# A change to a kernel

A Trainium2 kernel in raw Bass. Each change is traced through the code before it is run; then its result is given, and at the end why.

## The inputs

The reference program's inputs, by name, type and shape:

~~~text
x: float32 [64, 128, 128]
ctx_512: float32 [64, 120, 64]
L0_xattn_Wq: float32 [128, 128]
L0_xattn_Wkv: float32 [256, 64]
L0_xattn_Wo: float32 [128, 128]
L0_ffn_Wr: float32 [8, 128]
L0_ffn_br: float32 [8]
L0_ffn_W1: float32 [8, 512, 128]
L0_ffn_b1: float32 [8, 512]
L0_ffn_W2: float32 [8, 128, 512]
L0_ffn_b2: float32 [8, 128]
L1_xattn_ln1_g: float32 [128]
L1_xattn_ln1_b: float32 [128]
L1_xattn_ln2_g: float32 [128]
L1_xattn_ln2_b: float32 [128]
L1_xattn_a1_wq: float32 [16, 128, 32]
L1_xattn_a1_wk: float32 [16, 128, 32]
L1_xattn_a1_wv: float32 [16, 128, 32]
L1_xattn_a1_li1_w: float32 [512, 128]
L1_xattn_a1_li1_b: float32 [128]
L1_xattn_a1_lnx_g: float32 [128]
L1_xattn_a1_lnx_b: float32 [128]
L1_xattn_a1_lny_g: float32 [128]
L1_xattn_a1_lny_b: float32 [128]
L1_xattn_a1_ln3_g: float32 [128]
L1_xattn_a1_ln3_b: float32 [128]
L1_xattn_a1_li2_w: float32 [128, 512]
L1_xattn_a1_li2_b: float32 [512]
L1_xattn_a1_li3_w: float32 [512, 128]
L1_xattn_a1_li3_b: float32 [128]
L1_xattn_a2_wq: float32 [16, 128, 32]
L1_xattn_a2_wk: float32 [16, 64, 32]
L1_xattn_a2_wv: float32 [16, 64, 32]
L1_xattn_a2_li1_w: float32 [512, 128]
L1_xattn_a2_li1_b: float32 [128]
L1_xattn_a2_lnx_g: float32 [128]
L1_xattn_a2_lnx_b: float32 [128]
L1_xattn_a2_lny_g: float32 [64]
L1_xattn_a2_lny_b: float32 [64]
L1_xattn_a2_ln3_g: float32 [128]
L1_xattn_a2_ln3_b: float32 [128]
L1_xattn_a2_li2_w: float32 [128, 512]
L1_xattn_a2_li2_b: float32 [512]
L1_xattn_a2_li3_w: float32 [512, 128]
L1_xattn_a2_li3_b: float32 [128]
L1_ffn_router_w: float32 [128, 64]
L1_ffn_w1: float32 [64, 128, 128]
L1_ffn_w2: float32 [64, 64, 128]
~~~

## The kernel

This version passes the check below. Parts that the changes do not touch are left out, as marked.

~~~python
import concourse.bass as bass
from concourse import mybir
from contextlib import ExitStack
F32 = mybir.dt.float32
BF16 = mybir.dt.bfloat16
I32 = mybir.dt.int32
U32 = mybir.dt.uint32
ALU = mybir.AluOpType
ACT = mybir.ActivationFunctionType
AX = mybir.AxisListType
P = 128
TOK = 128
CTX = 120
LAT = 64
HEADS = 16
NG = 4
D0 = 8
# ... lines 18 to 23 stand in the diff
class Unit:
    def __init__(self, base, i, per, r):
        self.base, self.i, self.per, self.r = base, i, per, r
# ... lines 27 to 30 left out
def build_program(nc, t, out, NB=64):
# ... lines 32 to 45 left out
    with ctx:
        def sb(name, shape, dt=F32):
            return ctx.enter_context(nc.sbuf_tensor(name, shape, dt))
        def sem(name):
            return ctx.enter_context(nc.semaphore(name))
# ... lines 51 to 59 left out
        cst = sb("cst", [P, CST_WIDTH])
        cst_i = sb("cst_i", [P, CSTI_WIDTH], I32)
        ident = cst[:, 0:128]
        ones32 = cst[:, 128:160]
        iota64 = cst[:, 160:224]
        slot0 = cst[:, 224:232]
        kmask = cst[:, 232:236]
# ... lines 67 to 72 stand in the diff
        ltri = sb("ltri", [P, P], BF16)
        onesb = sb("onesb", [P, P], BF16)
        zeros = sb("zeros", [P, P])
        wqT0 = sb("wqT0", [P, P])
        wkvT0 = sb("wkvT0", [LAT, 2 * P])
        woT0 = sb("woT0", [P, P])
# ... lines 79 to 87 stand in the diff
        qT = sb("qT", [P, 2, 512])
        kT = sb("kT", [P, 512])
        kbd = sb("kbd", [P, NG, 512])
        vS = sb("vS", [P, 2, 512])
# ... lines 92 to 95 left out
        den = sb("den", [P, 2, HEADS])
        rd = sb("rd", [P, HEADS])
        rdx = sb("rdx", [P, 512])
        rS = sb("rS", [P, 512])
        oT = sb("oT", [P, 2, 512])
# ... lines 101 to 107 stand in the diff
        shared = sb("shared", [P, 1024])
        xxb = shared[:, 0:512].rearrange("p (u d) -> p u d", d=P)
# ... lines 110 to 117 left out
        z3T = sb("z3T", [P, P])
        xnS = sb("xnS", [P, 2, P])
        xnT = sb("xnT", [P, P])
# ... lines 121 to 161 left out
        etile, stile, btile = (rS[0:1, at:at + TILES0] for at in (0, P, 2 * P))
        etile_i = sb("etile_i", [1, TILES0], I32)
        base_i = sb("base_i", [1, TILES0], I32)
        kT2 = pTm
        pTb = kbd
# ... lines 167 to 173 stand in the diff
        cb = [vS[:, 0, :], vS[:, 1, :], oT[:, 0, :], oT[:, 1, :]]
        poS = pT[:, 0, :].rearrange("p (b d) -> p b d", d=P)
# ... lines 176 to 180 left out
        core = ctx.enter_context(nc.psum_tensor("core", [P, 4, 512], F32))
        bank = [core[:, i, :] for i in range(4)]
        bank += [ctx.enter_context(nc.psum_tensor(f"bank{i}", [P, 512], F32)) for i in range(4, 8)]
        sbank, tbank = bank[0:2], bank[2:4]
        obank, dbank = bank[4], bank[5]
        m0, m1 = bank[6], bank[7]
        s_const = sem("s_const")
        s_load0 = sem("s_load0")
        s_load = sem("s_load")
        s_x = [sem("s_x_first"), sem("s_x_rest")]
        s_ffnw = sem("s_ffnw")
# ... lines 192 to 199 stand in the diff
        s_max = sem("s_max")
        s_exp = sem("s_exp")
# ... lines 202 to 206 left out
        s_r = sem("s_r")
        s_rs = sem("s_rs")
# ... lines 209 to 215 stand in the diff
        s_cvar, s_crstd = sem("s_cvar"), sem("s_crstd")
        s_z, s_c = sem("s_z"), sem("s_c")
        s_ht = sem("s_ht")
        s_zT = sem("s_zT")
        s_qps, s_kps, s_vps = sem("s_qps"), sem("s_kps"), sem("s_vps")
# ... lines 221 to 226 left out
        s_z3, s_z3t, s_z3T = sem("s_z3"), sem("s_z3t"), sem("s_z3T")
# ... lines 228 to 231 left out
        s_xn, s_xnt, s_xnT = sem("s_xn"), sem("s_xnt"), sem("s_xnT")
# ... lines 233 to 263 left out
        N_LOADS = 2 * 17
        FIRST = min(8, NB // 2)
        NINIT = -(-(SLOTS0 // P) // P) + 2
        class Work:
# ... lines 268 to 274 left out
            def n(self, each, k=0):
                return self.i * (self.per * each) + ((self.base + self.off) * each + k)
            def l(self, each, k=0):
                return self.i * (self.per * each) + (self.off * each + k)
            def b(self, each, k=0):
                return self.i * (2 * each) + (self.first * each + k)
            def gb(self, each, k=0):
                return self.i * (2 * each) + ((self.base + self.first) * each + k)
# ... lines 283 to 297 left out
        def pipeline_b(eng, half):
# ... lines 299 to 302 left out
            def fixed(p):
                def at(d):
                    q = p + d
                    if 2 <= q < 2 * NB - 2:
                        return seq(0, q + 2)
                    ends = {-2: (0, 0, 0), 0: (1, 1, 0), 2 * NB - 1: (2 * NB - 2, NB - 2, 1),
                            2 * NB + 1: (2 * NB - 1, NB - 1, 1)}
                    return Work(0, 4, *ends[q], NB) if q in ends else None
# ... lines 311 to 336 left out
        def _(sp):
            x_v = t["x"].rearrange("b s d -> s b d")
            c_v = t["ctx"].rearrange("b s d -> s b d")
            sp.dma_start(cst[:, :], t["cst"]).then_inc(s_const, 16)
# ... lines 341 to 351 left out
            def load_layer1():
                for a in range(2):
                    for n, dst in (("wq", wq), ("wk", wk), ("wv", wv), ("li1", li1), ("li2", li2),
                                   ("li3", li3), ("b2c", b2c)):
                        rows = LAT if (a == 1 and n in ("wk", "wv")) else P
                        sp.dma_start(dst[a][0:rows, :], t[f"{n}{a}"]).then_inc(s_load, 16)
                    for n, dst in (("li1b", li1b), ("li3b", li3b), ("g_ln", g_ln), ("b_ln", b_ln)):
                        sp.dma_start(dst[a][:, :], t[f"{n}{a}"].partition_broadcast(P)).then_inc(s_load, 16)
                    for k, n in enumerate(("lnxg", "lnxb", "lnyg", "lnyb", "ln3g", "ln3b")):
                        rows = LAT if (a == 1 and n.startswith("lny")) else P
                        sp.dma_start(cols[0:rows, a, k:k + 1], t[f"{n}{a}"]).then_inc(s_load, 16)
            def start_lists():
# ... lines 364 to 367 left out
                for at in range(0, rows, P):
                    n = min(P, rows - at)
                    sp.dma_start(list0_rows[at:at + n, :], padlist0[0:n, :]).then_inc(s_init, 16)
# ... lines 371 to 381 left out
            def store_xn(v, dst):
                sp.wait_ge(s_xn, v.gb(1, 1))
# ... lines 384 to 386 left out
            def spread_keys(h):
                w = 4 * h.T
                for g in range(NG):
                    if g == 0:
                        sp.wait_ge(s_k, h.n(1, 1))
# ... lines 392 to 397 left out
            def half_a(at):
# ... lines 399 to 402 left out
                if at(0):
                    sp.dma_start(c_rows[at(0).batch], zeros4).then_inc(s_c0, 16)
# ... lines 405 to 410 left out
            def tile_ids(i, k, more):
                at = sp.value_load(base_i[0:1, bass.ds(i * RING + k, 1)], min_val=0,
# ... lines 413 to 416 left out
                sp.dma_start(ids[:, k:k + 1], list0_d[bass.ds(at, P), :]).then_inc(s_ids[k], 16)
# ... lines 418 to 475 left out
        def _(pe):
            mm, tr = nc.tensor.matmul, nc.tensor.transpose
            def scores(u, g):
                s, T = u.slot, u.T
                if g == 0:
                    pe.wait_ge(s_q, u.n(1, 1))
# ... lines 482 to 507 left out
            def values(u, g):
                s, T = u.slot, u.T
                pe.wait_ge(s_pt[g % 2], u.n(2, g // 2 + 1))
                if g == 0:
                    pe.wait_ge(s_v, u.n(1, 1))
                    if positive(n := u.n(1, 0)):
                        pe.wait_ge(s_oT, n)
                if u.base == 0:
                    for j in range(4):
                        last = mm(obank[32 * j:32 * j + 32, 0:P],
                                  vS[0:T, s, (4 * g + j) * 32:(4 * g + j + 1) * 32],
                                  pT[0:T, g % 2, j * P:(j + 1) * P], start=(g == 0), stop=(g == 3))
                else:
                    w = pT
                    if u.a == 0:
                        w = pTm
                        pe.wait_ge(s_ptm, u.b(4, g + 1))
                    for c in range(4):
                        last = mm(obank[32 * c:32 * c + 32, g * P:(g + 1) * P],
                                  vS[0:T, s, (4 * c + g) * 32:(4 * c + g + 1) * 32],
                                  w[0:T, g % 2, c * P:(c + 1) * P], start=True, stop=True)
                last.then_inc(s_pv, 1)
# ... lines 530 to 537 left out
            def router_transpose(v, b):
                pe.wait_ge(s_xn, v.gb(1, 1))
                tr(b[:, 0:P], xnS[:, v.bs, :], ident).then_inc(s_xnt, 1)
            def router_logits(v, b, w, n):
                pe.wait_ge(s_xnT, v.gb(1, 1))
                mm(b[:, 0:n], xnT[:, :], w[:, :], start=True, stop=True).then_inc(s_lgps, 1)
            def router_counts(v, b, n):
                pe.wait_ge(s_mask, v.gb(1, 1))
# ... lines 546 to 551 left out
            def inputs_T(h):
                if h.base == 0:
                    pe.wait_ge(s_c, h.n(1, 1))
                elif h.a:
                    pe.wait_ge(s_c, h.gb(1, 1))
                pe.wait_ge(s_z, h.n(1, 1))
                last = tr(m0[:, 0:P], zS[:, :], ident)
                if h.base == 0 or h.a:
                    last = tr(m0[0:LAT, P:P + CTX], cS[:, :], ident[0:CTX, 0:CTX])
                last.then_inc(s_ht, 1)
            def half_a(at):
                u, t, t2, t3, h, h2 = at(0), at(-1), at(-2), at(-3), at(1), at(2)
# ... lines 564 to 566 left out
                if h:
                    pe.wait_ge(s_zT, h.n(1, 1))
# ... lines 569 to 589 left out
                if t:
                    pe.wait_ge(s_oT, t.n(1, 1))
                    if h:
                        pe.wait_ge(s_zT, h.n(1, 1))
# ... lines 594 to 597 left out
                if t3:
                    if h:
                        pe.wait_ge(s_v, h.n(1, 1))
# ... lines 601 to 606 left out
                if h2:
                    if t:
                        pe.wait_ge(s_nvar, t.n(1, 1))
                    inputs_T(h2)
                if u:
                    values(u, 2)
# ... lines 613 to 628 stand in the diff
                k, i = u.r % RING, u.i + u.r // RING
                pe.wait_ge(s_g[k], u.base * 2 + i * 16 + 16)
                if positive(n := u.count(1, -1)):
                    pe.wait_ge(s_gT, n)
                tr(bank[q][:, 0:P], xg[:, k, :], ident).then_inc(s_gt, 1)
# ... lines 634 to 668 left out
            def end0(last):
                u = Unit(0, last, RING, RING - 1)
                out0(u.shift(-1), 0, expert(pe, last, RING - 2))
                hidden_t0(u, 1)
# ... lines 673 to 679 stand in the diff
                              start=True, stop=True)
                last.then_inc(done, 1)
            def score_rows(u):
                s, T = u.slot, u.T
                pe.wait_ge(s_q, u.n(1, 1))
                pe.wait_ge(s_k, u.n(1, 1))
                if positive(n := u.l(2, 0)):
                    pe.wait_ge(s_pexp, n)
                for c in range(4):
                    for g in range(NG):
                        r = slice(32 * g, 32 * g + 32)
                        last = mm(core[:, g, c * T:(c + 1) * T], qT[r, s, c * P:(c + 1) * P],
                                  kT2[r, s, c * T:(c + 1) * T], start=True, stop=True)
                last.then_inc(s_score, 1)
            def denominators(t):
# ... lines 695 to 703 stand in the diff
                pe.wait_ge(s_v, t.n(1, 1))
                if t.a == 0:
                    pe.wait_ge(s_pmask, t.b(2, 2))
                for g in range(NG):
                    w = pTb[:, g, :] if t.a else pTmb[g // 2][:, g % 2, :]
                    for c in range(4):
                        last = mm(obank[32 * c:32 * c + 32, g * P:(g + 1) * P],
                                  vS[0:T, s, (4 * c + g) * 32:(4 * c + g + 1) * 32],
                                  w[0:T, c * P:(c + 1) * P], start=True, stop=True)
                last.then_inc(s_val, 1)
            def score_columns(u):
                s, T = u.slot, u.T
                pe.wait_ge(s_nmT, u.l(1, 1))
                for c in range(4):
                    for g in range(NG):
                        r = slice(32 * g, 32 * g + 32)
                        mm(core[0:T, g, c * P:(c + 1) * P], kT2[r, s, c * T:(c + 1) * T],
                           qT[r, s, c * P:(c + 1) * P], start=(c == 0), stop=False,
                           skip_group_check=True)
                    for g in range(NG):
                        r = slice(32 * g, 32 * g + 32)
                        last = mm(core[0:T, g, c * P:(c + 1) * P], pick[r, c, 0:T], nmT[r, :],
# ... lines 726 to 741 stand in the diff
                    pe.wait_ge(s_z3, t2.l(1, 1))
                    tr(m1[:, 0:P], z3[:, :], ident).then_inc(s_z3t, 1)
# ... lines 744 to 754 stand in the diff
                    last.then_inc(s_li3, 1)
                if h:
                    pe.wait_ge(s_zT, h.n(1, 1))
# ... lines 758 to 766 stand in the diff
                if h:
                    if t:
                        pe.wait_ge(s_oTb, t.l(1, 1))
                    project(h, obank, wq[h.a], zT[:, :], TOK, s_qps)
# ... lines 771 to 782 stand in the diff
                    last.then_inc(s_li1, 1)
                if h:
                    pe.wait_ge(s_k, h.n(1, 1))
                    mm(dbank[0:h.T, :], y[:, :], wv[h.a][0:h.rk, :], start=True, stop=True)\
                        .then_inc(s_vps, 1)
                if t:
                    pe.wait_ge(s_xo, t.l(1, 1))
                if t4 and t4.a:
                    router_logits(t4, m0, rw1, E1)
                    pe.wait_ge(s_lg, t4.gb(1, 1))
# ... lines 793 to 800 stand in the diff
                pe.wait_ge(s_h, u.count(1, 1))
                pe.wait_ge(s_hT, u.count(1, -1))
                pe.nop(nofuse=True)
                tr(bank[4 + q][:, 0:P], glu[:, q, :], ident).then_inc(s_htr, 1)
# ... lines 805 to 834 left out
            def step_c(i, k):
# ... lines 836 to 841 left out
                tr(bank[q][0:E1, 0:P], poS[:, k, 0:E1], ident).then_inc(s_pot, 1)
# ... lines 843 to 853 left out
        def _(act):
            af = nc.scalar.activation
# ... lines 856 to 870 left out
            def pt_even(u, g):
# ... lines 872 to 874 left out
                af(pT[0:u.T, 0, :], tbank[0][0:u.T, :], ACT.Copy).then_inc(s_pt[0], 1)
            def copy_spread(t, width):
# ... lines 877 to 879 left out
                af(rS[:, 0:width], dbank[:, 0:width], ACT.Copy).then_inc(s_rs, 1)
            def inputs_T(h):
                act.wait_ge(s_ht, h.n(1, 1))
                if h.base == 0 or h.a:
                    af(cT[:, :], m0[0:LAT, P:P + CTX], ACT.Copy)
                af(zT[:, :], m0[:, 0:P], ACT.Copy).then_inc(s_zT, 1)
            def copy_xnT(v, b):
                act.wait_ge(s_xnt, v.gb(1, 1))
                af(xnT[:, :], b[:, 0:P], ACT.Copy).then_inc(s_xnT, 1)
            act.wait_ge(s_x[0], 32)
            def half_a(at):
                u, t, t2, h, h2 = at(0), at(-1), at(-2), at(1), at(2)
# ... lines 892 to 896 left out
                if h2:
                    if positive(n := h2.n(1, 0)):
                        act.wait_ge(s_ht, n)
                    act.nop(nofuse=True)
                    af(cS[:, :], ctx_sb[:, h2.batch, :], ACT.Copy).then_inc(s_c, 1)
# ... lines 902 to 908 left out
                if h2:
                    inputs_T(h2)
            pipeline_a(act, half_a, before_loop=lambda: act.wait_ge(s_x[1], 32))
            def relu(u, q):
                act.wait_ge(s_htr, u.count(1, 1))
                if positive(n := u.count(1, -1)):
                    act.wait_ge(s_yps, n)
# ... lines 916 to 958 stand in the diff
                    af(e4[:, :], v8[:, 0:TOPK], ACT.Exp, bias=nv0[:, :]).then_inc(s_el, 1)
                if t2:
                    act.wait_ge(s_li2, t2.l(1, 1))
                    for c in range(4):
# ... lines 963 to 968 stand in the diff
                act.wait_ge(s_h, u.count(1, -1))
                af(silu[:, q, 0:I1], bank[2 + q][:, 0:I1], ACT.Silu).then_inc(s_sil, 1)
            def last_slot(u, k, q):
                act.wait_ge(s_y, u.count(1, 1))
                af(ylast[96:128, k, :], bank[6 + q][96:128, 0:P], ACT.Copy).then_inc(s_yl, 1)
# ... lines 974 to 985 left out
            def step_c(i, k):
# ... lines 987 to 990 left out
                af(poS[:, k, 0:E1], pover[:, bass.ds(i * RC + k, 1), :].rearrange("p o e -> p (o e)"),
                   ACT.Copy).then_inc(s_po, 1)
# ... lines 993 to 995 left out
                af(poT[0:E1, k, :], bank[k % 2][0:E1, 0:P], ACT.Copy).then_inc(s_poT, 1)
# ... lines 997 to 1002 left out
        def _(pool):
# ... lines 1004 to 1054 left out
                def after(last):
                    for k in range(RING - LAG, RING):
                        scatter(Unit(base, last, RING, k), k, dst, idx)
# ... lines 1058 to 1063 left out
            def mask_pair(u, k):
                pool.wait_ge(s_pexp, u.l(2, k + 1))
                pool.nop(nofuse=True)
                if k == 0 and positive(n := u.l(1, 0)):
                    pool.wait_ge(s_val, n)
# ... lines 1069 to 1073 left out
            def half_b(at):
                u, t, t2, t3, t6, h2 = at(0), at(-1), at(-2), at(-3), at(-6), at(2)
# ... lines 1076 to 1086 left out
                if h2:
# ... lines 1088 to 1093 left out
                    if h2.a:
                        pool.wait_ge(s_cvar, h2.b(1, 1))
                        pool.nop(nofuse=True)
                        rstd(st_c, CTX).then_inc(s_crstd, 1)
                if t3 and t3.a:
                    pool.wait_ge(s_nvar, t3.gb(1, 1))
                    pool.nop(nofuse=True)
                    rstd(st_n).then_inc(s_nrstd, 1)
                if h2:
                    pool.wait_ge(s_xvar, h2.l(1, 1))
# ... lines 1104 to 1111 stand in the diff
                        pool.nop(nofuse=True)
                    g_.tensor_tensor(xxb[:, h2.ring, :], xx[:, :], li1b[h2.a][:, :], ALU.add)\
                        .then_inc(s_xxb, 1)
                if t6 and t6.a:
                    pool.wait_ge(s_dest, t6.gb(1, 1))
                    pool.nop(nofuse=True)
# ... lines 1118 to 1137 left out
            def step_c(i, k):
# ... lines 1139 to 1144 left out
                g_.tensor_tensor(csum2[:, k % 2, 0:256], cb[k][:, 0:256], cb[k][:, 256:512],
                                 ALU.add).then_inc(s_cs, 1)
# ... lines 1147 to 1152 left out
        def _(dve):
            v_ = nc.vector
            def after():
                dve.drain()
            def copy(o, i):
                return v_.tensor_copy(o, i)
# ... lines 1159 to 1178 left out
            def pt_odd(u, g):
# ... lines 1180 to 1182 left out
                copy(pT[0:u.T, 1, :], tbank[1][0:u.T, :]).then_inc(s_pt[1], 1)
            def denominators(u):
                dve.wait_ge(s_exp, u.n(4, 4))
                v_.reciprocal(rd[:, :], den[:, u.slot, :])
                after()
                if positive(n := u.n(1, 0)):
                    dve.wait_ge(s_r, n)
                if u.base == 0:
                    last = copy(rdx[:, 0:P].rearrange("p (j g x) -> p j g x", j=4, x=D0),
                                rd[:, :].rearrange("p (g j) -> p j g", j=4).unsqueeze(3)
                                .to_broadcast([P, 4, 4, D0]))
                else:
                    last = copy(rdx[:, :].rearrange("p (h x) -> p h x", x=D1),
                                rd[:, :].unsqueeze(2).to_broadcast([P, HEADS, D1]))
                last.then_inc(s_rd, 1)
            def finish_core(u, width):
                dve.wait_ge(s_rs, u.n(1, 1))
                dve.wait_ge(s_pv, u.n(4, 4))
                v_.tensor_tensor(oT[:, u.slot, 0:width], obank[:, 0:width], rS[:, 0:width],
                                 ALU.mult).then_inc(s_oT, 1)
            def bcast(col, n):
                return col.unsqueeze(2).to_broadcast([P, 4, n])
# ... lines 1205 to 1211 left out
            copy(ltri[:, :], xx[:, :]).then_inc(s_made, 1)
# ... lines 1213 to 1218 left out
            def project_a(h):
                s = h.slot
                dve.wait_ge(s_qps, h.n(1, 1))
                copy(qT[:, s, 0:P], m1[:, 0:P]).then_inc(s_q, 1)
                if positive(n := h.n(16, 0)):
                    dve.wait_ge(s_kd[3], n)
                v_.tensor_tensor(kT[:, 0:4 * CTX].rearrange("p (j t) -> p j t", j=4),
                                 m1[:, P:P + CTX].unsqueeze(1).to_broadcast([P, 4, CTX]),
                                 bcast(kmask, CTX), ALU.mult).then_inc(s_k, 1)
# ... lines 1228 to 1233 left out
                last.then_inc(s_v, 1)
# ... lines 1235 to 1246 left out
            def dest_a(v):
# ... lines 1248 to 1262 left out
                copy(dest[:, s, 0:1], dest_f[:, 0:1]).then_inc(s_dest, 1)
            def half_a(at):
                u, t, t2, t3, h, h2 = at(0), at(-1), at(-2), at(-3), at(1), at(2)
# ... lines 1266 to 1272 left out
                if t2:
                    dve.wait_ge(s_nrstd, t2.n(1, 1))
                    if positive(n := t2.pair(16)):
                        dve.wait_ge(s_xnd[t2.bs], n)
                    normalise(xnS[:, t2.bs, :], xres[:, t2.batch, :], st_n).then_inc(s_xn, 1)
# ... lines 1278 to 1282 left out
                if h2:
                    dve.wait_ge(s_hrstd, h2.n(1, 1))
                    normalise(zS[:, :], xres[:, h2.batch, :], st_h).then_inc(s_z, 1)
# ... lines 1286 to 1297 left out
                if t2:
                    dve.wait_ge(s_lgps, t2.n(1, 1))
                    v_.tensor_tensor(lg[:, 0:E0], dbank[:, 0:E0], br0[:, :], ALU.add).then_inc(s_lg, 1)
# ... lines 1301 to 1313 left out
            v_.tensor_reduce(etile[:, :], mp, AX.X, ALU.add)
            v_.tensor_tensor(mp2, mp, nt_f[:, 0:7].unsqueeze(1).to_broadcast([1, TILES0, 7]), ALU.mult)
            after()
            v_.tensor_reduce(stile[:, :], mp2, AX.X, ALU.add)
            after()
            v_.tensor_tensor(btile[:, :], tilenum, stile[:, :], ALU.subtract)
            after()
            v_.tensor_scalar(stile[:, :], etile[:, :], float(NTOK), None, ALU.mult)
# ... lines 1322 to 1347 stand in the diff
                                      max_val=E0 - 1)
            def tokens_T(u, q):
# ... lines 1350 to 1352 left out
                copy(xgT[:, q, :], bank[q][:, 0:P]).then_inc(s_gT, 1)
# ... lines 1354 to 1381 left out
            def context_norm(h, step):
                if step == 0:
                    norm_stats(st_c, ctx_sb[:, h.batch, :], s_cvar, CTX)
                else:
                    dve.wait_ge(s_crstd, h.b(1, 1))
                    if positive(n := h.n(1, 0)):
                        dve.wait_ge(s_ht, n)
                    dve.nop(nofuse=True)
                    normalise(cS[:, :], ctx_sb[:, h.batch, :], st_c, CTX).then_inc(s_c, 1)
# ... lines 1391 to 1400 left out
            def second_norm(h):
                src = xp[:, h.bs, :] if h.a else xres[:, h.batch, :]
                dve.wait_ge(s_hrstd, h.n(1, 1))
                v_.scalar_tensor_tensor(tmp[:, :], src, st_h[:, 6:7], g_ln[h.a][:, :],
                                        ALU.subtract, ALU.mult)
# ... lines 1406 to 1408 left out
                v_.scalar_tensor_tensor(xx[:, :], tmp[:, :], st_h[:, 9:10], b_ln[h.a][:, :],
                                        ALU.mult, ALU.add)
                after()
# ... lines 1412 to 1425 stand in the diff
                v_.max(out=v8[:, :], in_=lg[:, :])
                after()
                v_.tensor_scalar(nv0[:, :], v8[:, 0:1], -1.0, None, ALU.mult).then_inc(s_v8, 1)
                v_.max_index(i8[:, :], v8[:, :], lg[:, :])
                after()
                copy(i8f[:, :], i8[:, 0:TOPK])
                after()
                v_.tensor_tensor(oh4[:, :, :], iota64.unsqueeze(1).to_broadcast([P, TOPK, E1]),
# ... lines 1434 to 1437 left out
                copy(mask_b[:, :], mask_f[:, :]).then_inc(s_mask, 1)
            def positions(v):
                dve.wait_ge(s_cum, v.gb(1, 1))
# ... lines 1441 to 1445 left out
                v_.scalar_tensor_tensor(over[:, :], pos[:, :], float(CAP), mask_f[:, :],
                                        ALU.is_ge, ALU.mult).then_inc(s_pos, 1)
            def destinations(v):
# ... lines 1449 to 1463 left out
                copy(dest[:, s, :], dest_f[:, :]).then_inc(s_dest, 1)
            def row_maxima(u):
                T = u.T
                dve.wait_ge(s_score, u.l(1, 1))
                v_.tensor_reduce(nm[:, :].rearrange("p (g k) -> p g k", g=NG)[:, :, 0:4],
                                 core[:, :, 0:4 * T].rearrange("p g (c t) -> p g c t", c=4),
                                 AX.X, ALU.max, negate=True).then_inc(s_nm, 1)
            def half_b(at):
                u, t, t2, t3, t4, t5, t6 = (at(0), at(-1), at(-2), at(-3), at(-4), at(-5), at(-6))
                h, h2 = at(1), at(2)
                if t2:
                    dve.wait_ge(s_3rstd, t2.l(1, 1))
                    normalise(z3[:, :], xo[:, :], st_3).then_inc(s_z3, 1)
# ... lines 1477 to 1483 stand in the diff
                if t3:
                    dve.wait_ge(s_ss, t3.l(1, 1))
                    dve.wait_ge(s_li3, t3.l(1, 1))
                    dst = xres[:, t3.batch, :] if t3.a else xp[:, t3.bs, :]
                    v_.tensor_tensor(dst, m1[:, 0:P], ss[:, :], ALU.add).then_inc(s_sum, 1)
# ... lines 1489 to 1505 left out
                if t:
# ... lines 1507 to 1509 left out
                        dve.wait_ge(s_ss, n)
                    v_.tensor_tensor(xo[:, :], m0[:, 0:P], xxb[:, t.ring, :], ALU.add)\
# ... lines 1512 to 1519 stand in the diff
                if t5 and t5.a:
                    positions(t5)
                if t3 and t3.a:
                    dve.wait_ge(s_nrstd, t3.gb(1, 1))
# ... lines 1524 to 1535 left out
            def gate(u, q):
                dve.wait_ge(s_sil, Unit(0, u.i, RING, u.r).count(1, 1))
                dve.wait_ge(s_htr, u.count(1, -1))
                v_.tensor_tensor(glu[:, q, q * I1:(q + 1) * I1], bank[2 + q][:, I1:2 * I1], silu[:, q, 0:I1],
                                 ALU.mult).then_inc(s_h, 1)
            def gate_T(u, q):
                dve.wait_ge(s_htr, u.count(1, 1))
                dve.wait_ge(s_yps, u.count(1, -1))
                copy(h0T[:, q, 0:P], bank[4 + q][:, 0:P]).then_inc(s_hT, 1)
            def result1(i, k, d):
# ... lines 1546 to 1550 left out
                v_.tensor_scalar(yS[:, k, :], bank[6 + k % 2][:, 0:P], wcol[:, k:k + 1], None,
                                 ALU.mult).then_inc(s_y, 1)
# ... lines 1553 to 1572 left out
            def step_c(i, k):
# ... lines 1574 to 1576 left out
                v_.tensor_tensor(acc[:, k, :],
                                 xres[:, bass.ds(i * RC + k, 1), :].rearrange("p o d -> p (o d)"),
                                 bank[2 + q][:, 0:P], ALU.add).then_inc(s_acc, 1)
                dve.wait_ge(s_cs, u.count(1, 1))
                v_.tensor_tensor(acc2[:, k, :], csum2[:, q, 0:P], csum2[:, q, P:2 * P], ALU.add)
# ... lines 1582 to 1584 left out
                v_.tensor_tensor(outS[:, k, :], acc[:, k, :], acc2[:, k, :], ALU.add)\
                    .then_inc(s_fin, 1)
            for k in range(RC):
                step_c(0, k)
# ... lines 1589 to 1595 stand in the diff
    c = np.zeros((P, CST_WIDTH), np.float32)
    p = np.arange(P)
# ... lines 1598 to 1601 left out
    c[:, 232:236] = (p[:, None] // D0) % 4 == np.arange(4)
    c[:, 236] = -0.5
# ... lines 1604 to 1609 stand in the diff
    for s in range(2):
        n[:, 256 + s] = p + TOK * s - 2 * TOK
        for k in range(TOPK):
            n[:, 258 + 4 * s + k] = k * ntok + p + TOK * s - 2 * TOK
# ... lines 1614 to 1663 left out
~~~

## The check

Each version is built for the chip and then run in the instruction-level simulator with its race detector on. The run must end, and the outputs must be finite and agree with the reference within bounds. A version can fail by a data race, a semaphore race, a deadlock, NaN or inf, wrong values, a read of memory that it has not written, or a refusal by the build. The simulator fills memory that was never written with NaN and refuses most reads of bytes that still belong to an earlier tile.

## Change 1, to the kernel above

~~~diff
--- before.py
+++ after.py
@@ -18,6 +18,7 @@
 D1 = 32
 E0, FF0 = 8, 512
 E1, TOPK, CAP, I1 = 64, 4, 128, 64
+SCALE = float(D1) ** -0.5
 EPS = 1e-5
 def positive(n):
     return not isinstance(n, int) or n > 0
@@ -67,6 +68,7 @@
         neghalf = cst[:, 236:237]
         tilenum = cst[0:1, 238:238 + TILES0]
         pick = cst[:, 318:830].rearrange("p (c t) -> p c t", c=4)
+        headcol = cst[:, 830:958].rearrange("p (g m) -> p g m", g=NG)
         padlist0 = cst_i[:, 0:128]
         padlist1 = cst_i[:, 128:256]
         tokid = cst_i[:, 256:258]
@@ -79,9 +81,9 @@
         wrT0 = sb("wrT0", [P, E0])
         br0 = sb("br0", [P, E0])
         rw1 = sb("rw1", [P, E1])
-        wq, wk, wv, li1, li2, li3, bv = ([sb(f"{n}{a}", [P, 512]) for a in (1, 2)]
-                                         for n in ("wq", "wk", "wv", "li1", "li2", "li3", "bv"))
-        bq, bk, b2c = ([sb(f"{n}{a}", [P, 4]) for a in (1, 2)] for n in ("bq", "bk", "b2c"))
+        wq, wk, wv, li1, li2, li3 = ([sb(f"{n}{a}", [P, 512]) for a in (1, 2)]
+                                     for n in ("wq", "wk", "wv", "li1", "li2", "li3"))
+        b2c = [sb(f"b2c{a}", [P, 4]) for a in (1, 2)]
         li1b, li3b, g_ln, b_ln = ([sb(f"{n}{a}", [P, P]) for a in (1, 2)]
                                   for n in ("li1b", "li3b", "g_ln", "b_ln"))
         cols = sb("cols", [P, 2, 6])
@@ -101,7 +103,10 @@
         zS = sb("zS", [P, P])
         zT = sb("zT", [P, P])
         cS = sb("cS", [CTX, LAT])
-        cT = sb("cT", [LAT, CTX])
+        yT = sb("yT", [P, P])
+        cT = yT[0:LAT, 0:CTX]
+        denS = sb("denS", [P, P])
+        denT = sb("denT", [P, P])
         yb = sb("yb", [P, 2, P])
         tmp = sb("tmp", [P, P])
         xx = sb("xx", [P, P])
@@ -167,7 +172,6 @@
         pTmb = (prob, pT)
         nm = padlist0.bitcast(F32)
         nmT = padlist1.bitcast(F32)
-        lnden = rdx
         list1 = kbd[:, 0, 0:2 * (E1 + 4)].rearrange("p (e c) -> p e c", c=2)
         list1_i = list1.bitcast(I32)
         y127 = kbd[0:E1, 1, 0:P]
@@ -192,8 +196,6 @@
         s_made = sem("s_made")
         s_init = sem("s_init")
         s_c0 = sem("s_c0")
-        s_prep = sem("s_prep")
-        s_prep_pe = sem("s_prep_pe")
         s_q, s_k, s_v = sem("s_q"), sem("s_k"), sem("s_v")
         s_kd = [sem(f"s_kd{g}") for g in range(NG)]
         s_s = sem("s_s")
@@ -209,7 +211,7 @@
         s_oT = sem("s_oT")
         s_score, s_nm, s_nmt, s_nmT = sem("s_score"), sem("s_nm"), sem("s_nmt"), sem("s_nmT")
         s_scoreT, s_pexp, s_pmask = sem("s_scoreT"), sem("s_pexp"), sem("s_pmask")
-        s_den, s_ln, s_rden = sem("s_den"), sem("s_ln"), sem("s_rden")
+        s_den, s_denS, s_rden = sem("s_den"), sem("s_denS"), sem("s_rden")
         s_val, s_oTb = sem("s_val"), sem("s_oTb")
         s_hvar, s_hrstd = sem("s_hvar"), sem("s_hrstd")
         s_xvar, s_xrstd = sem("s_xvar"), sem("s_xrstd")
@@ -613,16 +615,6 @@
                 if t3:
                     pe.wait_ge(s_cumr, t3.n(1, 1))
             pipeline_a(pe, half_a)
-            pe.wait_ge(s_load, 16 * N_LOADS)
-            for a in range(2):
-                rk = LAT if a else P
-                pe.wait_ge(s_prep, 3 * a + 1)
-                for c in range(4):
-                    w = slice(c * P, (c + 1) * P)
-                    mm(m0[:, c:c + 1], wq[a][:, w], cols[:, a, 1:2], start=True, stop=True)
-                    mm(m0[:, 4 + c:5 + c], wk[a][0:rk, w], cols[0:rk, a, 3:4], start=True, stop=True)
-                    mm(m0[:, 8 + c:9 + c], li2[a][:, w], cols[:, a, 5:6], start=True, stop=True)
-                mm(m1[:, :], tmp[0:rk, :], wv[a][0:rk, :], start=True, stop=True).then_inc(s_prep_pe, 1)
             pe.wait_ge(s_map, 1)
             pe.wait_ge(s_ffnw, 64)
             def tokens_in(u, q):
@@ -673,7 +665,7 @@
                 out0(u, 1, expert(pe, last, RING - 1))
             tokens_in(Unit(0, 0, RING, 0), 0)
             ring_rounds(pe, TILES0, tile0, end0)
-            pe.wait_ge(s_prep, 6)
+            pe.wait_ge(s_load, 16 * N_LOADS)
             def project(h, b, w, x, T, done):
                 for c in range(4):
                     last = mm(b[:, c * T:(c + 1) * T], w[:, c * P:(c + 1) * P], x,
@@ -695,9 +687,9 @@
                 pe.wait_ge(s_pexp, t.l(2, 2))
                 for g in range(NG):
                     for c in range(4):
-                        last = mm(dbank[32 * c:32 * c + 32, g * P:(g + 1) * P],
-                                  ones32[0:t.T, :], pTb[0:t.T, g, c * P:(c + 1) * P],
-                                  start=True, stop=True)
+                        last = mm(dbank[32 * c:32 * c + 32, 0:P],
+                                  headcol[0:t.T, g, :], pTb[0:t.T, g, c * P:(c + 1) * P],
+                                  start=(g == 0), stop=(g == 3))
                 last.then_inc(s_den, 1)
             def values_b(t):
                 s, T = t.slot, t.T
@@ -726,16 +718,9 @@
                                   start=False, stop=(c == 3), skip_group_check=True)
                 last.then_inc(s_scoreT, 1)
             def half_b(at):
-                u, t, t2, t3, t4, t5, h, h2 = (at(0), at(-1), at(-2), at(-3), at(-4), at(-5),
-                                               at(1), at(2))
-                y = cT if h and h.a else zT
+                u, t, t2, t3, t4, t5, h = (at(0), at(-1), at(-2), at(-3), at(-4), at(-5), at(1))
                 if u:
                     score_rows(u)
-                if t:
-                    if u:
-                        pe.wait_ge(s_v, u.n(1, 1))
-                    denominators(t)
-                    values_b(t)
                 if t3:
                     pe.wait_ge(s_gelu, t3.l(1, 1))
                 if t2:
@@ -744,11 +729,26 @@
                 if t4 and t4.a:
                     pe.wait_ge(s_xn, t4.gb(1, 1))
                     tr(m1[:, P:2 * P], xnS[:, t4.bs, :], ident).then_inc(s_xnt, 1)
-                if t2:
-                    pe.wait_ge(s_z3T, t2.l(1, 1))
-                if t4 and t4.a:
-                    pe.wait_ge(s_xnT, t4.gb(1, 1))
+                if h:
+                    if h.a:
+                        pe.wait_ge(s_c, h.gb(1, 1))
+                    pe.wait_ge(s_z, h.n(1, 1))
+                    last = tr(m0[:, 0:P], zS[:, :], ident)
+                    if h.a:
+                        last = tr(m0[0:LAT, P:P + CTX], cS[:, :], ident[0:CTX, 0:CTX])
+                    last.then_inc(s_ht, 1)
+                if t:
+                    if u:
+                        pe.wait_ge(s_v, u.n(1, 1))
+                    denominators(t)
+                    if u:
+                        pe.wait_ge(s_q, u.n(1, 1))
+                    values_b(t)
                 if t3:
+                    if t2:
+                        pe.wait_ge(s_z3T, t2.l(1, 1))
+                    if t4 and t4.a:
+                        pe.wait_ge(s_xnT, t4.gb(1, 1))
                     for c in range(4):
                         last = mm(m1[:, 0:P], hT[:, c * P:(c + 1) * P], li3[t3.a][:, c * P:(c + 1) * P],
                                   start=(c == 0), stop=(c == 3))
@@ -758,9 +758,10 @@
                 if u:
                     pe.wait_ge(s_nm, u.l(1, 1))
                     tr(m0[:, 0:P], nm[:, :], ident).then_inc(s_nmt, 1)
+                y = cT if h and h.a else yT
                 if h:
                     if t:
-                        pe.wait_ge(s_ln, t.l(1, 1))
+                        pe.wait_ge(s_denS, t.l(1, 1))
                     project(h, dbank, wk[h.a][0:h.rk, :], y[:, :], h.T, s_kps)
                 if u:
                     score_columns(u)
@@ -771,12 +772,17 @@
                 if t2:
                     if t3:
                         pe.wait_ge(s_sum, t3.l(1, 1))
+                    pe.wait_ge(s_z3T, t2.l(1, 1))
+                    if t4 and t4.a and not t3:
+                        pe.wait_ge(s_xnT, t4.gb(1, 1))
                     for c in range(4):
                         last = mm(m1[:, c * P:(c + 1) * P], li2[t2.a][:, c * P:(c + 1) * P],
                                   z3T[:, :], start=True, stop=True)
                     last.then_inc(s_li2, 1)
                 if t:
                     pe.wait_ge(s_oTb, t.l(1, 1))
+                    if u:
+                        pe.wait_ge(s_nmT, u.l(1, 1))
                     for g in range(4):
                         last = mm(m0[:, 0:P], oT[:, t.slot, g * P:(g + 1) * P],
                                   li1[t.a][:, g * P:(g + 1) * P], start=(g == 0), stop=(g == 3))
@@ -793,8 +799,6 @@
                 if t5 and t5.a:
                     router_counts(t5, m0, E1)
                     pe.wait_ge(s_cumr, t5.gb(1, 1))
-                if h2:
-                    inputs_T(h2)
             pipeline_b(pe, half_b)
             pe.wait_ge(s_w1, 32)
             def glu_t(u, q):
@@ -916,43 +920,48 @@
                 af(h0T[:, q, :], bank[4 + q][:, :], ACT.Relu).then_inc(s_hT, 1)
             ring_rounds(act, TILES0, lambda i, k, more: relu(Unit(0, i, RING, k), k % 2),
                         lambda last: None)
-            def keys(h):
-                act.wait_ge(s_kps, h.l(1, 1))
-                T = h.T
-                for c in range(4):
-                    last = af(kT2[:, h.slot, c * T:(c + 1) * T], dbank[:, c * T:(c + 1) * T],
-                              ACT.Identity, bias=bk[h.a][:, c:c + 1])
-                last.then_inc(s_k, 1)
+            def inputs_b(h):
+                act.wait_ge(s_ht, h.n(1, 1))
+                if positive(n := h.l(1, 0)):
+                    act.wait_ge(s_vps, n)
+                if h.a:
+                    af(cT[:, :], m0[0:LAT, P:P + CTX], ACT.Identity,
+                       bias=cols[0:LAT, 1, 3:4], scale=cols[0:LAT, 1, 2:3])
+                else:
+                    af(yT[:, :], m0[:, 0:P], ACT.Identity, bias=cols[:, 0, 3:4], scale=cols[:, 0, 2:3])
+                af(zT[:, :], m0[:, 0:P], ACT.Identity, bias=cols[:, h.a, 1:2], scale=cols[:, h.a, 0:1])\
+                    .then_inc(s_zT, 1)
             def half_b(at):
                 u, t, t2, t4, t5, h = at(0), at(-1), at(-2), at(-4), at(-5), at(1)
+                if t2:
+                    act.wait_ge(s_z3t, t2.l(1, 1))
+                    if t4 and t4.a:
+                        act.wait_ge(s_xnt, t4.gb(1, 1))
+                    af(z3T[:, :], m1[:, 0:P], ACT.Identity, bias=cols[:, t2.a, 5:6], scale=cols[:, t2.a, 4:5])\
+                        .then_inc(s_z3T, 1)
+                if t4 and t4.a:
+                    act.wait_ge(s_xnt, t4.gb(1, 1))
+                    af(xnT[:, :], m1[:, P:2 * P], ACT.Copy).then_inc(s_xnT, 1)
                 if h:
-                    inputs_T(h)
+                    inputs_b(h)
                 if t:
                     act.wait_ge(s_den, t.l(1, 1))
-                    af(lnden[:, :], dbank[:, :], ACT.Ln).then_inc(s_ln, 1)
-                    act.wait_ge(s_ln, t.l(1, 1))
                     if positive(n := t.l(1, 0)):
-                        act.wait_ge(s_oTb, n)
-                    af(rS[:, :], lnden[:, :], ACT.Exp, scale=-1.0).then_inc(s_rden, 1)
-                if t4 and t4.a:
-                    act.wait_ge(s_xnt, t4.gb(1, 1))
-                if t2:
-                    act.wait_ge(s_z3t, t2.l(1, 1))
-                    af(z3T[:, :], m1[:, 0:P], ACT.Copy).then_inc(s_z3T, 1)
-                if t4 and t4.a:
-                    af(xnT[:, :], m1[:, P:2 * P], ACT.Copy).then_inc(s_xnT, 1)
+                        act.wait_ge(s_rden, n)
+                    af(denS[:, :], dbank[:, 0:P], ACT.Copy).then_inc(s_denS, 1)
                 if u:
                     act.wait_ge(s_nmt, u.l(1, 1))
                     af(nmT[:, :], m0[:, 0:P], ACT.Copy).then_inc(s_nmT, 1)
                 if h:
-                    keys(h)
+                    act.wait_ge(s_kps, h.l(1, 1))
+                    af(kT2[:, h.slot, 0:4 * h.T], dbank[:, 0:4 * h.T], ACT.Copy).then_inc(s_k, 1)
                 if u:
                     act.wait_ge(s_scoreT, u.l(1, 1))
                     if positive(n := u.l(1, 0)):
                         act.wait_ge(s_val, n)
                     for k in range(2):
-                        af(pTb[0:u.T, 2 * k:2 * k + 2, :], core[0:u.T, 2 * k:2 * k + 2, :], ACT.Exp)\
-                            .then_inc(s_pexp, 1)
+                        af(pTb[0:u.T, 2 * k:2 * k + 2, :], core[0:u.T, 2 * k:2 * k + 2, :], ACT.Exp,
+                           scale=SCALE).then_inc(s_pexp, 1)
                 if t5 and t5.a:
                     act.wait_ge(s_v8, t5.b(1, 1))
                     af(expl[:, :], lg[:, :], ACT.Exp, bias=nv0[:, :], accum_out=esum[:, :])
@@ -963,6 +972,11 @@
                         last = af(hT[:, c * P:(c + 1) * P], m1[:, c * P:(c + 1) * P], ACT.Gelu,
                                   bias=b2c[t2.a][:, c:c + 1])
                     last.then_inc(s_gelu, 1)
+                if h:
+                    act.wait_ge(s_vps, h.l(1, 1))
+                    if positive(n := h.l(1, -1)):
+                        act.wait_ge(s_val, n)
+                    af(vS[0:h.T, h.slot, :], dbank[0:h.T, :], ACT.Copy).then_inc(s_v, 1)
             pipeline_b(act, half_b)
             def silu_part(u, q):
                 act.wait_ge(s_hps, u.count(1, 1))
@@ -1104,8 +1118,9 @@
                     pool.nop(nofuse=True)
                     rstd(st_x)
                     pool.drain()
-                    pool.wait_ge(s_ht, h2.n(1, 0))
-                    pool.nop(nofuse=True)
+                    if positive(n := h2.n(1, 0)):
+                        pool.wait_ge(s_ht, n)
+                        pool.nop(nofuse=True)
                     normalise(zS[:, :], xx[:, :], st_x).then_inc(s_z, 1)
                     if positive(n := h2.l(1, -3)):
                         pool.wait_ge(s_xo, n)
@@ -1322,26 +1337,11 @@
             after()
             v_.scalar_tensor_tensor(base_i[:, :], btile[:, :], float(P), stile[:, :], ALU.mult, ALU.add)
             copy(etile_i[:, :], etile[:, :]).then_inc(s_map, 1)
-            SCALE = float(D1) ** -0.5
             dve.wait_ge(s_init, 16 * NINIT)
             v_.memset(nm[:, :], 0.0)
             dve.wait_ge(s_load, 16 * N_LOADS)
             for a in range(2):
-                rk = LAT if a else P
-                if a:
-                    after()
-                copy(tmp[0:rk, :], cols[0:rk, a, 3:4].to_broadcast([rk, P])).then_inc(s_prep, 1)
-                dve.wait_ge(s_prep_pe, a + 1)
-                v_.tensor_scalar(bq[a][:, :], m0[:, 0:4], SCALE, None, ALU.mult)
-                copy(bk[a][:, :], m0[:, 4:8])
-                v_.tensor_tensor(b2c[a][:, :], m0[:, 8:12], b2c[a][:, :], ALU.add)
-                copy(bv[a][:, :], m1[:, :]).then_inc(s_prep, 1)
-                v_.tensor_scalar(wq[a][:, :], wq[a][:, :], cols[:, a, 0:1], SCALE, ALU.mult, ALU.mult)
-                v_.tensor_scalar(wk[a][0:rk, :], wk[a][0:rk, :], cols[0:rk, a, 2:3], None, ALU.mult)
-                v_.tensor_scalar(wv[a][0:rk, :], wv[a][0:rk, :], cols[0:rk, a, 2:3], None, ALU.mult)
                 v_.tensor_tensor(li3b[a][:, :], li3b[a][:, :], li1b[a][:, :], ALU.subtract)
-                v_.tensor_scalar(li2[a][:, :], li2[a][:, :], cols[:, a, 4:5], None, ALU.mult)\
-                    .then_inc(s_prep, 1)
             dve.wait_ge(s_ffnw, 64)
             def expert(i, k):
                 return dve.value_load(etile_i[0:1, bass.ds(i * RING + k, 1)], min_val=0,
@@ -1412,14 +1412,16 @@
                 norm_stats(st_x, xx[:, :], s_xvar)
             def queries(h):
                 dve.wait_ge(s_qps, h.n(1, 1))
-                v_.tensor_tensor(qT[:, h.slot, :].rearrange("p (c t) -> p c t", c=4),
-                                 obank[:, :].rearrange("p (c t) -> p c t", c=4),
-                                 bcast(bq[h.a][:, :], TOK), ALU.add).then_inc(s_q, 1)
-            def values(h):
-                T = h.T
-                dve.wait_ge(s_vps, h.l(1, 1))
-                v_.tensor_tensor(vS[0:T, h.slot, :], dbank[0:T, :], bv[h.a][0:T, :], ALU.add)\
-                    .then_inc(s_v, 1)
+                copy(qT[:, h.slot, :], obank[:, :]).then_inc(s_q, 1)
+            def reciprocals(t):
+                dve.wait_ge(s_denS, t.l(1, 1))
+                v_.transpose(out=denT[:, :], in_=denS[:, :])
+                after()
+                v_.reciprocal(rd[:, :].rearrange("p (g b) -> p b g", g=NG),
+                              denT[:, :].rearrange("p (b m) -> p b m", b=4)[:, :, 0:NG])
+                after()
+                v_.transpose(out=rS[:, :].rearrange("p (h x) -> p h x", x=D1),
+                             in_=rd[:, :].unsqueeze(2).to_broadcast([P, HEADS, D1])).then_inc(s_rden, 1)
             def choose(v):
                 dve.wait_ge(s_lg, v.gb(1, 1))
                 dve.nop(nofuse=True)
@@ -1477,7 +1479,8 @@
                 if u:
                     row_maxima(u)
                 if t:
-                    dve.wait_ge(s_rden, t.l(1, 1))
+                    reciprocals(t)
+                    after()
                     dve.wait_ge(s_val, t.l(1, 1))
                     v_.tensor_tensor(oT[:, t.slot, :], obank[:, :], rS[:, :], ALU.mult)\
                         .then_inc(s_oTb, 1)
@@ -1512,8 +1515,6 @@
                         .then_inc(s_xo, 1)
                     after()
                     norm_stats(st_3, xo[:, :], s_3var)
-                if h:
-                    values(h)
                 if t4 and t4.a:
                     dve.wait_ge(s_lgps, t4.gb(1, 1))
                     copy(lg[:, :], m0[:, 0:E1]).then_inc(s_lg, 1)
@@ -1589,7 +1590,7 @@
             with dve.Fori(1, NB // RC) as i:
                 for k in range(RC):
                     step_c(i, k)
-CST_WIDTH = 238 + 80 + 512
+CST_WIDTH = 238 + 80 + 512 + 128
 CSTI_WIDTH = 256 + 2 + 8
 def constants(np, NB):
     ntok = NB * TOK
@@ -1604,6 +1605,8 @@
     c[:, 238:318] = np.arange(80)
     for k in range(4):
         c[p % 32 == k, 318 + 128 * k:318 + 128 * k + 128] = 1.0
+    for g in range(4):
+        c[:, 830 + 32 * g + g] = 1.0
     n = np.zeros((P, CSTI_WIDTH), np.int32)
     n[:, 0:128] = ntok + np.arange(P)
     n[:, 128:256:2] = (TOPK * ntok + p)[:, None]
~~~

### Trace

1. The hunks, in order.
- `SCALE` becomes a module constant.
- `headcol` is a view of `cst` columns 830:958.
- `bq`, `bk`, `bv` go. `yT`, `denS`, `denT` come, and `cT` becomes `yT[0:LAT, 0:CTX]`. `lnden`, `s_prep`, `s_prep_pe` go, and `s_ln` becomes `s_denS`.
- PE: the weight-preparation block goes and `s_load` is waited before phase B. `denominators` accumulates in `dbank[:, 0:P]`. `half_b` moves the input transposes from stage h2 to stage h and reorders the m0, m1 and dbank work.
- ACT: `keys` becomes a copy, `inputs_b` applies the norm affine, z3T gains the affine, denS and vS copies are added, and Exp takes `scale=SCALE`.
- Pool: the `s_ht` wait is guarded by `positive`.
- DVE: weight folding goes, `reciprocals` comes, `queries` is a copy, `values` goes.
- Constants: 128 more columns.

2. Space and constants. The width is 238+80+512+128 = 958, which ends `headcol` exactly. Per partition, `bv` frees 4096 bytes; cst, yT, denS and denT add 512 each and cT frees 480, so use falls. The constant `c[:, 830+32g+g] = 1` puts a one in column g of block g.

3. Are the denominators right? `dbank[32c:32c+32, 0:P]` accumulates `headcol[:, g, :]` over g, so row 32c+g holds the sum for head (c,g) and rows 4..31 of a quadrant hold zero. Four groups are open together, one for each c. The Trainium skill's PSUM page says groups in different quadrants of one bank are independent, and each c has its own quadrant. Closed.

4. Does `reciprocals` restore the old layout? The Vector transpose works on 32x32 blocks, as the Trainium skill's VectorE page states. So `denT[32c+i, 32b+m] = denS[32c+m, 32b+i]`. With m in 0:4, `rd[32c+i, 4g+b]` is the reciprocal for token 32b+i. The second transpose takes block h=4g+b, constant over x, and gives `rS[32c+x, (4g+b)*32+i]`, which is column g*128+token. For c=1, g=2, token 37 (b=1, i=5): rd[37, 9], then rS[32+x, 293], and 2*128+37 = 293. `obank` has that layout in `values_b`. Zeros in m≥4 are never inverted. Each dependent pair has `after()` between. The operands are fp32 SBUF with 32-multiple blocks; the skill does not mention a broadcast input to the transpose, so a small doubt remains about the builder.

5. Arithmetic. Before, `wq` carried gain and SCALE; now zT = z*lnxg+lnxb and SCALE moves into Exp. nm holds the unscaled negative maximum, added before Exp, so exp(SCALE*(s-max)) is the same. Column indices 0..5 match the load order lnxg, lnxb, lnyg, lnyb, ln3g, ln3b. For a=1, `cols[0:LAT, 1, 2:3]` matches 64 rows. `b2c` is no longer amended, but ln3b now enters z3T before `li2`. Agrees.

6. Are the weights and `cols` loaded before ACT reads them? ACT waits for `s_ht` of the first B unit, which PE raises after `pe.wait_ge(s_load, 16 * N_LOADS)`. N_LOADS = 34 = 2*(7+4+6). Closed. After phase A, PE goes on at `pe.wait_ge(s_map, 1)`, raised by DVE after its phase A work.

7. Stage trips. `fixed` puts units at q = -2, 0, 2, 3, ..., 2NB-3, 2NB-1, 2NB+1. At p=-3, h=unit0. At p=-2, u=unit0 and h2=unit1. At p=-1, t=unit0 and h=unit1, with no u. At p=2, u=unit2 and h=unit3, with no t.

8. dbank. Order: denominators(t), denS, `wait s_denS`, K projection, `wait s_k`, V projection, vS copy. Does the next K projection wait for the vS read where t is absent, at p=2? No `s_denS` is waited there. PE waits `s_zT` for h first, which ACT raises after its vS copy of unit2 at the end of stage 1; the ACT queue is strict FIFO. Closed. At p=-1 u is absent, and denominators(unit0) waits `s_pexp`, which ACT raises a stage after the vS copy of unit0. Dense stages wait `s_v` of u directly.

9. obank. DVE used to read Q and then V, so `s_v` covered Q. Now `s_v` comes from ACT, and the added `pe.wait_ge(s_q, u.n(1, 1))` stands before `values_b(t)`. With no u, `score_rows` of that unit waited `s_q` earlier. The Q projection waits `s_oTb`. Closed.

10. m0. The transposes for h come early; the preceding stage ended with waits for `s_xo`, `s_lg` and `s_cumr`. The nm transpose follows `s_zT`, and li1 follows `s_nmT`. With no u, li1 follows `s_zT`. At p=-1 the preceding nm read was waited in `score_columns`. Closed.

11. m1. The z3 transpose follows `s_gelu` of t3, or with no t3 follows `s_z3`, which DVE raises after its sum. ACT reads only after both transposes (`s_xnt` is waited when t4.a). li3 waits z3T and xnT; li2 waits `s_sum`, `s_z3T`, and `s_xnT` when t3 is missing. Closed.

12. SBUF reuse. yT and zT are overwritten after `s_vps >= h.l(1,0)`, the last projection of the preceding unit; for the first, `s_ht` stands after PE's phase A reads. vS slot reuse waits `s_val >= h.l(1,-1)`: for unit 5 that is 4, so units 0..3 are done, and slot 1 was unit 3's. denS waits `s_rden >= t.l(1,0)`, raised after the second transpose. rS and rd now have only DVE users in B.

13. Can the later transposes close a cycle? Pool's `normalise` for h2 waits for PE's transpose of h in the same stage. Besides the waits of `score_rows(u)` and, when h.a, `s_c` of h, all raised in earlier stages, that needs `s_z` of h from pool's previous stage, `s_gelu` of t3 and `s_xn` of t4 from the previous stage, and `s_z3` of t2, DVE's first work in the stage. `s_z3` needs `s_3rstd`, whose pool line is left out; it is not guessed at. DVE's `context_norm` waits `s_ht` too, but z3 is printed ahead of it in `half_b`. ACT's vS copy waits `s_vps`, which needs li1 and `s_k`, both independent of it. No cycle appears in the printed lines.

14. Semaphores. `s_v` passes from DVE in A to ACT in B, but ACT's first increment follows `s_vps` from PE, which had consumed A's count. `s_ht` and `s_zT` still rise once a unit.

15. Weighing. Nothing printed fails. The riskiest new access is the K projection over dbank while ACT copies vS at a stage without t; `pe.wait_ge(s_zT, h.n(1, 1))` closes it. What doubt is left is the builder's view of the broadcast transpose and the omitted pool order. The forecast is that it passes.

Verdict before the run: it passes the check (chance of passing: 80 in 100).

### Result

The version passed the check.

## Why change 1 passed

A near version failed with a data race:

~~~text
PsumBankConflict: PSUM bank conflict (core 0): PE WRITE(bank7) and the earlier Activation READ(bank7) both use PSUM bank 7, partitions 0-31, and nothing orders them: the earlier instruction is Activation instruction #3391 and engine PE is only synchronized with Activation instructions through #3390.
Prior Instruction I-9186 : ACT Activation wait:S[s_xnt]>=127 out=[dt.float32@xnT_set:[[128, 128], [1, 128]]] in=[dt.float32@bank7_set+128:[[512, 128], [1, 128]], 0, 1, 0] func=ActivationFunctionType.Copy  update:S[s_xnT]++1
[cut]
~~~

From that version to this one:

~~~diff
--- before.py
+++ after.py
@@ -197,6 +197,4 @@
         s_init = sem("s_init")
         s_c0 = sem("s_c0")
-        s_prep = sem("s_prep")
-        s_prep_pe = sem("s_prep_pe")
         s_q, s_k, s_v = sem("s_q"), sem("s_k"), sem("s_v")
         s_kd = [sem(f"s_kd{g}") for g in range(NG)]
@@ -776,4 +774,6 @@
                         pe.wait_ge(s_sum, t3.l(1, 1))
                     pe.wait_ge(s_z3T, t2.l(1, 1))
+                    if t4 and t4.a and not t3:
+                        pe.wait_ge(s_xnT, t4.gb(1, 1))
                     for c in range(4):
                         last = mm(m1[:, c * P:(c + 1) * P], li2[t2.a][:, c * P:(c + 1) * P],
~~~

The weakest point is `m1`, bank 7, in a stage that has t2 and t4 but no t3. PE transposes z3 into `m1[:, 0:P]` and xnS into `m1[:, P:2 * P]`. Activation reads them in that order, z3T and then xnT, and PE's li2 matmuls overwrite all four column blocks.

The starting kernel waited `s_xnT` whenever `t4 and t4.a`. The change moves that wait under `if t3:`, beside li3. Without t3, and with no u or h to bring a later Activation wait, li2 would have only `s_z3T`, which Activation raises one instruction before its xnT copy. The added `if t4 and t4.a and not t3:` wait restores the order.

The near version lacks that wait. Its message shows PE synchronized through #3390 while the read of bank 7 at column 128 is #3391, waiting `s_xnt` >= 127. The PE line is cut; it is likely the first li2 matmul. `fixed` leaves positions 2NB-2 and 2NB empty, so p = 2NB+3 has t2 at 2NB+1 and t4 at 2NB-1, but no t3, u or h. With NB=64 and base NB, t4's first = NB-2 gives 64+62+1 = 127, matching the message. The other differing lines delete unused semaphores.

The rule is in the message and in the Trainium skill's PSUM page: two engines must not touch the same bank and quadrant unordered, even at different columns.

On a chip. No chip run of this version is shown, and a pass in the simulator leaves that open.

The trace in hindsight. The forecast was right. Step 11 decided it: li2 waits "`s_xnT` when t3 is missing". It did not work out the stage, p = 2NB+3, where the wait matters.

Step 10 is false in "With no u, li1 follows `s_zT`": at p = 2NB+2, t is at 2NB+1 and there is no h, so no `s_zT` wait stands there. `m0` is still safe, since the preceding stage's `s_nmT` wait in `score_columns` and the `s_lg` and `s_cumr` waits after the router's reads cover its earlier reads. The same step's "The nm transpose follows `s_zT`" likewise has no such wait in a stage with u and no h, as at p = 0, where the preceding stage's `s_xo` wait covers `m0`.

Step 13 left Pool's order open because its lines are left out, and step 4 left the builder's view of the broadcast transpose open. The pass settles both for the build and the simulator.

To carry over. When a wait that guards a shared PSUM bank moves under one pipeline stage's condition, check the fill and drain trips where that stage is absent but a later writer of the bank still runs.
